# Low-rank adapter branches, causal sigmoid attention and log-domain Sinkhorn mixing

A Trainium2 kernel in raw Bass, and a series of changes to it. Each change is traced through the code, then its result is given.

Setup builds adapter tables in DRAM (`tab_m`, `tab_c`, `tab_lg`, `tab_av`, `tab_t2`) mostly from tensor-engine products staged through views of buffers that the main loops use later: `c_stage` lies in `bt`, `mst` and `c24` in `mbd`, and `ws` in `av` and `soft`. The first loop runs eight bodies of two groups `u`: the tensor engine transposes and multiplies, the scalar engine evaluates a sigmoid through Abs, Exp, Ln and Exp, the vector engine takes the minimum and subtracts, and the pool engine spreads gathered rows and applies the causal mask. Steps of a log-domain normalisation, made of scans, logarithms and exponentials, are interleaved with the bodies of both loops. The last loop sums `ut` by `t2` and `obd` by `av` in banks 4 to 7 of `ps`, the vector engine adds the sums into `xt`, and the sync engine stores the result. Every engine runs its own program, and explicit semaphore counts order all of these steps.

## The inputs

The reference program's inputs, by name, type and shape:

~~~text
x: float32 [128, 64, 1024]
itok_B_3_7: int32 [128]
itok_B_4_50: int32 [128]
L0_cond_A: float32 [8, 1024, 16]
L0_cond_B: float32 [8, 16, 1024]
L0_attn_bv_q: float32 [4, 256]
L0_attn_bv_k: float32 [4, 256]
L0_attn_bv_v: float32 [4, 256]
L0_cond2_A: float32 [64, 1024, 16]
L0_cond2_B: float32 [64, 16, 1024]
L0_ffn_W_res: float32 [16, 1024]
L0_ffn_W_pre: float32 [4, 1024]
L0_ffn_W_post: float32 [4, 1024]
L0_ffn_H_res_base: float32 [4, 4]
L0_ffn_H_pre_base: float32 [4]
L0_ffn_H_post_base: float32 [4]
L0_ffn_gate: float32 [1]
L0_ffn_W_branch: float32 [256, 256]
~~~

## The kernel

This version passes the check below. Parts that the changes do not touch are left out, as marked.

~~~python
from contextlib import ExitStack
import concourse.bass as bass
from concourse import mybir
ALU = mybir.AluOpType
ACT = mybir.ActivationFunctionType
AX = mybir.AxisListType.X
F32 = mybir.dt.float32
I32 = mybir.dt.int32
U32 = mybir.dt.uint32
P = 128
B, T, D = 128, 64, 1024
H, HD, R = 4, 256, 16
NA1, NA2 = 8, 64
NPAIR = B // 2
NGRP = NPAIR // 4
NBODY = NGRP // 2
NCH = D // P
NLG = 24 + R
TAU = 0.1
EPS = 1.1920929e-07
SCALE = 4.0 * float(HD) ** -0.5
CP = 16
NCHAIN = 2
NBATCH = NPAIR // (CP * NCHAIN)
HALF = 50
PER_BODY = 24
BPB = NBODY // NBATCH
C_ID, C_SEL, C_MQ, C_MR, C_M8, C_M4, C_CAU, C_EYE = 0, 128, 192, 194, 196, 204, 208, 272
NCON = 288
def program(nc, io):
    with ExitStack() as ctx:
        def sb(name, shape, dt=F32):
            return ctx.enter_context(nc.sbuf_tensor(name, shape, dt))
        def sem(name, n=None):
            if n is None:
                return ctx.enter_context(nc.semaphore(name))
            return [ctx.enter_context(nc.semaphore(f"{name}{i}")) for i in range(n)]
        tab_m = nc.dram_tensor("tab_m", [NA1 * R, H * R], F32).ap()
        tab_c = nc.dram_tensor("tab_c", [NA1 * R * NA2, H * R], F32).ap()
        tab_lg = nc.dram_tensor("tab_lg", [NA2 * R, NLG], F32).ap()
        tab_av = nc.dram_tensor("tab_av", [NA1 * R, D], F32).ap()
        tab_t2 = nc.dram_tensor("tab_t2", [NA2, P, HD], F32).ap()
# ... lines 43 to 64 left out
        brow = sb("brow", [P, 2, 2, D])
        bt = sb("bt", [P, 2, 2, NCH, P])
        cbuf = sb("cbuf", [P, 8192])
        a2_tab = cbuf[:, :]
        ut = cbuf[:, 0:4096].rearrange("p (u j c) -> p u j c", u=2, j=4)
        t2 = cbuf[:, 4096:8192].rearrange("p (u k c) -> p u k c", u=2, k=8)
        av = sb("av", [P, 2, D])
        soft = sb("soft", [P, 2, 4, H * T])
        prob = sb("prob", [P, 2, 4, H * T])
        c_stage = bt[:, :, :, :, :].rearrange("p u w k c -> p (u w k c)")
        obd = sb("obd", [P, 2, H * P])
        ubuf = sb("ubuf", [P, 2, H * P])
        mbd = sb("mbd", [P, 2, H, P])
        cbd = sb("cbd", [P, 2, H, 4 * R])
        lbd = sb("lbd", [P, 2, 4 * NLG])
        bn1 = sb("bn1", [P, 2, P])
        bn2 = sb("bn2", [P, 2, P])
        xb2 = sb("xb2", [P, 2, P])
        btc = sb("btc", [P, 2, P + T])
# ... lines 84 to 98 left out
        ps = ctx.enter_context(nc.psum_tensor("ps", [P, 8, 512], F32))
# ... lines 100 to 102 left out
        a1t = o_all[:, 12:16, :].rearrange("p g c -> p (g c)")
        wct = ubuf[:, 0, 0:NCH * 24]
        wbr = ubuf[:, 1, :]
        bvt = sb("bvt", [H, 3, HD])
        bst = sb("bst", [H, 3, HD])
        bal = sb("bal", [H, 4])
        vqc = sb("vqc", [P, 2, 2, H])
        mst = mbd[:, 0, :, :]
        c24 = mbd[0:24, :, :, :].rearrange("p u h c -> p (u h c)")
        ws = [av[:, u, :].rearrange("p (j c) -> p j c", j=H) for u in range(2)]
        ws += [soft[:, u, :, :].rearrange("p j c -> p (j c)").rearrange("p (j c) -> p j c", j=H)
               for u in range(2)]
        eps_c = sb("eps_c", [P, 1])
        idx_av = sb("idx_av", [P, 2], U32)
        mout = cbd[:, 0, 0, :]
        lgs = prob[:, 0, :, :].rearrange("p j c -> p (j c)")
        lgo = prob[:, 1, :, :].rearrange("p j c -> p (j c)")
        in_con = sem("in_con"); in_ids = sem("in_ids"); in_a1 = sem("in_a1"); in_b2 = sem("in_b2")
        in_a2 = sem("in_a2"); in_w = sem("in_w"); in_bv = sem("in_bv"); in_h = sem("in_h")
        bind = sem("bind"); bind_t = sem("bind_t"); bind_c = sem("bind_c")
        a1_scaled = sem("a1_scaled"); vrow = sem("vrow"); avt_made = sem("avt_made")
        tm_mm = sem("tm_mm"); tm_mask = sem("tm_mask"); tm_made = sem("tm_made")
        tc_mm = sem("tc_mm"); tc_ev = sem("tc_ev"); tc_out = sem("tc_out")
        tl_mm = sem("tl_mm"); tl_ev = sem("tl_ev"); tl_t = sem("tl_t"); tl_ev2 = sem("tl_ev2")
        tw_mm = sem("tw_mm"); tw_ev = sem("tw_ev")
        tw_out = sem("tw_out", 4)
        tab_out = sem("tab_out"); tg_out = sem("tg_out"); gate_ok = sem("gate_ok")
        gexp = sem("gexp"); link_ok = sem("link_ok"); ix_ok = sem("ix_ok", 2)
        idx_ok = sem("idx_ok"); nx_ok = sem("nx_ok", 2); t2_copy = sem("t2_copy"); zeros_ok = sem("zeros_ok")
        x_in = sem("x_in", 4); b_in = sem("b_in", 2); rows_in = sem("rows_in", 2)
        wt_mm = sem("wt_mm", 2); wt_ok = sem("wt_ok", 2); cp_ok = sem("cp_ok", 2)
        xb_mm = sem("xb_mm", 2); bn_ok = sem("bn_ok", 2);
        bt_ok = sem("bt_ok", 2); q_mm = sem("q_mm", 2); q_ok = sem("q_ok", 2)
        s_mm = sem("s_mm", 2); s_abs = sem("s_abs", 2); s_e = sem("s_e", 2); s_ln = sem("s_ln", 2)
        s_min = sem("s_min", 2); s_exp = sem("s_exp", 2); p_ok = sem("p_ok", 2)
# ... lines 138 to 146 left out
        t2_in = sem("t2_in", 2); av_in = sem("av_in", 2); ob_ok = sem("ob_ok", 2)
        u_ok = sem("u_ok", 2); ut_mm = sem("ut_mm", 2); ut_ok = sem("ut_ok", 2)
        f_mm = sem("f_mm", 4); f_ok = sem("f_ok", 4); out_ok = sem("out_ok", 4)
        def bc(ap, axis, shape):
            return ap.unsqueeze(axis).broadcast_to(shape)
        block = ctx.enter_context(nc.Block())
        @block.sync
        def _(sp):
            sp.dma_start(ids[:, :], io["ids2"].unsqueeze(0)).then_inc(in_ids, 16)
            sp.dma_start(bvt[:, :, :], io["bv"].rearrange("k h c -> h k c")).then_inc(in_bv, 16)
            sp.dma_start(con[:, :], io["con"]).then_inc(in_con, 16)
            sp.dma_start(rowno[:, :], io["rowno"]).then_inc(in_con, 16)
            sp.dma_start(id1r[:, :], io["id1r"]).then_inc(in_con, 16)
            sp.dma_start(id2r[:, :], io["id2r"]).then_inc(in_con, 16)
            sp.dma_start(a1c, io["a1c"]).then_inc(in_a1, 16)
            sp.dma_start(a1t, io["a1t"]).then_inc(in_a1, 16)
            sp.dma_start(b2_tab.rearrange("p (i c) -> p i c", i=NA2),
                         io["b2g"].rearrange("i p c -> p i c")).then_inc(in_b2, 16)
            sp.dma_start(wct, io["wct"]).then_inc(in_w, 16)
            sp.dma_start(wbr.rearrange("p (k c) -> p k c", k=2),
                         io["w_branch"].rearrange("(k p) c -> p k c", p=P)).then_inc(in_w, 16)
            sp.dma_start(a2_tab, io["a2c"]).then_inc(in_a2, 16)
            for k, w in enumerate(("h_res", "h_pre", "h_post")):
                n0, n1 = (0, 16, 20, 24)[k:k + 2]
                sp.dma_start(base24[:, n0:n1], bass.AP(io[w].tensor, 0, [[0, P], [1, n1 - n0]])
                             ).then_inc(in_h, 16)
            sp.dma_start(gate[:, 0:1], bass.AP(io["gate"].tensor, 0, [[0, P], [1, 1]])
                         ).then_inc(in_h, 16)
            sp.wait_ge(avt_made, 2)
            sp.dma_start(tab_av, a1t).then_inc(tab_out, 16)
            sp.wait_ge(tm_made, 1)
            sp.dma_start(tab_m, mout).then_inc(tab_out, 16)
            sp.wait_ge(tc_ev, 16)
            sp.dma_start(tab_c.rearrange("(p i) c -> p (i c)", p=P), c_stage).then_inc(tc_out, 16)
            sp.wait_ge(tl_ev2, 8)
            sp.dma_start(tab_lg.rearrange("(k p) c -> p k c", p=P)[:, :, 0:24],
                         lgo[:, 0:8 * 24].rearrange("p (k c) -> p k c", c=24)).then_inc(tg_out, 16)
            sp.wait_ge(tl_ev, 3)
            gram = tab_lg.rearrange("(i k s r) c -> k s r i c", k=4, s=2, r=R)
            for k in range(4):
                for s in range(2):
                    p0 = (2 * k + s) * R
                    sp.dma_start(gram[k, s, :, :, 24:NLG],
                                 lgs[p0:p0 + R, 0:256].rearrange("p (i s c) -> p s i c", s=2, c=R)
                                 [:, s]).then_inc(tg_out, 16)
            sp.dma_start(tab_t2[:, 0:H * R, :], io["a2t"]).then_inc(t2_copy, 16)
            sp.wait_ge(tc_mm, 16)
            def load_a(body, first=False):
                for u in range(2):
                    if not first:
                        sp.wait_ge(xb_mm[u], 2 * body)
                    for k in range(2):
                        sp.dma_start(xt[:, u, 2 * k:2 * k + 2, :],
                                     io["x"][bass.ds(((body * 2 + u) * 2 + k) * 2, 2)]
                                     .rearrange("n p c -> p n c")).then_inc(x_in[2 * u + k], 16)
            load_a(0, first=True)
# ... lines 203 to 205 left out
            def adapters(u, body):
                return [sp.value_load(ids[0:1, bass.ds((body * 2 + u) * 8 + q, 1)], min_val=0,
                                      max_val=NA2 - 1) for q in range(8)]
            def load_t2(u, i2):
                for q in range(8):
                    sp.dma_start(t2[:, u, q, :],
                                 tab_t2[bass.ds(i2[q], 1)].rearrange("i k c -> (i k) c")
                                 ).then_inc(t2_in[u], 16)
            def load_x(u, body, first=False):
                for k in range(2):
                    if not first:
                        sp.wait_ge(out_ok[2 * u + k], 16 * body)
                    sp.dma_start(xt[:, u, 2 * k:2 * k + 2, :],
                                 io["xrow"][bass.ds(((body * 2 + u) * 2 + k) * 2, 2)]
                                 .rearrange("n p c -> p n c")).then_inc(x_in[2 * u + k], 16)
            def store_c(u, body):
                for k in range(2):
                    for j in (2 * k, 2 * k + 1):
                        sp.wait_ge(f_ok[j], 4 * body + 2 * u + 2)
                    sp.dma_start(io["out"][bass.ds(((body * 2 + u) * 2 + k) * 2, 2)]
                                 .rearrange("n p c -> p n c"),
                                 xt[:, u, 2 * k:2 * k + 2, :]).then_inc(out_ok[2 * u + k], 16)
            for u in range(2):
                sp.wait_ge(xb_mm[u], 2 * NBODY)
                for k in range(2):
                    sp.wait_ge(tw_out[2 * u + k], 16 * 8)
            sp.wait_ge(t2_copy, 16)
            sp.wait_ge(tw_mm, 32)
            for u in range(2):
                load_t2(u, adapters(u, 0))
                load_x(u, 0, first=True)
            with sp.Fori(0, NBODY - 1) as body:
                for u in range(2):
                    i2 = adapters(u, body + 1)
                    store_c(u, body)
# ... lines 241 to 247 left out
        def _(pe):
            pe.wait_ge(in_con, 64)
            pe.wait_ge(bind, 1)
            for w in range(2):
                for k in range(2):
                    mm = pe.transpose(ps[:, 0, (2 * w + k) * H:(2 * w + k + 1) * H],
                                      bst[:, w, k * P:(k + 1) * P], ident[0:H, 0:H])
            mm.then_inc(bind_t, 1)
            for h in range(H):
                mm = pe.matmul(ps[:, 1 + h // 2, (h % 2) * HD:(h % 2 + 1) * HD],
                               ident[0:H, h:h + 1].broadcast_to([H, P]), bst[:, 1, :],
                               start=True, stop=True)
            mm.then_inc(vrow, 1)
            pe.wait_ge(a1_scaled, 2)
            for h in range(H):
                for k in range(2):
                    c = (2 * h + k) * P
                    mm = pe.matmul(ps[:, 3, h * P:(h + 1) * P], a1qk[:, c:c + P], a1c[:, c:c + P],
                                   start=(k == 0), stop=(k == 1))
            mm.then_inc(tm_mm, 1)
            pe.wait_ge(in_b2, 16)
            b2v = b2_tab.rearrange("p (i k r) -> p i k r", i=NA2, k=NCH)
            n = 0
            for half in range(2):
                for h in range(H):
                    for s in range(2):
                        if n >= 4:
                            pe.wait_ge(tc_ev, n - 3)
                        for k in range(2):
                            c = 2 * h + k
                            mm = pe.matmul(ps[:, 4 + n % 4, 0:HD], a1v[:, c * P:(c + 1) * P],
                                           b2v[:, 32 * half + 16 * s:32 * half + 16 * s + 16, c, :],
                                           start=(k == 0), stop=(k == 1))
                        mm.then_inc(tc_mm, 1)
                        n += 1
            pe.wait_ge(in_w, 32)
# ... lines 284 to 286 left out
            for s in range(2):
                for c in range(NCH):
                    mm = pe.matmul(ps[0:24, s, :], wct[:, c * 24:(c + 1) * 24],
                                   a2_tab[:, c * D + s * 512:c * D + (s + 1) * 512],
                                   start=(c == 0), stop=(c == NCH - 1))
                mm.then_inc(tl_mm, 1)
            for i in range(8):
                for c in range(NCH):
                    for k in range(4):
                        a = a2_tab[:, c * D + (4 * i + k) * 2 * R:c * D + (4 * i + k + 1) * 2 * R]
                        mm = pe.matmul(ps[32 * k:32 * k + 32, 2, i * 2 * R:(i + 1) * 2 * R], a, a,
                                       start=(c == 0), stop=(c == NCH - 1))
            mm.then_inc(tl_mm, 1)
            pe.wait_ge(tl_ev, 2)
            for k in range(8):
                mm = pe.matmul(ps[:, 0, k * 24:(k + 1) * 24],
                               c24[:, k * P:(k + 1) * P], ident[0:24, 0:24],
                               start=True, stop=True)
            mm.then_inc(tl_t, 1)
            pe.wait_ge(tc_ev, 16)
            for g in range(8):
                for j in range(H):
# ... lines 309 to 311 left out
                    for k in range(2):
                        c = 2 * j + k
                        mm = pe.matmul(ps[:, 4 + j, 0:HD],
                                       a2_tab[:, c * D + g * P:c * D + (g + 1) * P],
                                       wbr[:, k * HD:(k + 1) * HD], start=(k == 0), stop=(k == 1))
                    mm.then_inc(tw_mm, 1)
            def turn_b(u, body, first=False):
                pe.wait_ge(b_in[u], 32 * (body + 1))
                for w in range(2):
                    for k in range(2):
                        if not (first and u == 0 and w == 0):
                            pe.wait_ge(wt_ok[k], 4 * body + 2 * u + w)
                        for c in range(4):
                            mm = pe.transpose(ps[:, k, c * P:(c + 1) * P],
                                              brow[:, u, w, (4 * k + c) * P:(4 * k + c + 1) * P],
                                              ident)
                        mm.then_inc(wt_mm[k], 1)
            def xb(u, w, body, first=False):
                if w == 0:
# ... lines 331 to 336 left out
                for c in range(NCH):
                    for j in range(4):
                        mm = pe.matmul(ps[32 * j:32 * j + 32, 2 + u, w * P:(w + 1) * P],
                                       bt[:, u, w, c, 32 * j:32 * j + 32],
                                       xt[:, u, j, c * P:(c + 1) * P],
                                       start=(c == 0), stop=(c == NCH - 1))
                mm.then_inc(xb_mm[u], 1)
            def turn(u, body):
                pe.wait_ge(bn_ok[u], 2 * body + 2)
                pe.transpose(ps[:, 2 + u, 256:384], btc[:, u, 0:P], ident)
            def query(u, body):
                pe.wait_ge(cp_ok[u], body + 1)
                pe.wait_ge(bd_ok[u], 3 * body + 1)
                for h in range(H):
                    mm = pe.matmul(ps[:, 2 + u, h * T:(h + 1) * T], mbd[:, u, h, :],
                                   btc[:, u, P:P + T], start=True, stop=True)
                mm.then_inc(q_mm[u], 1)
            def score(u, body, first=False):
                pe.wait_ge(q_ok[u], body + 1)
# ... lines 356 to 377 left out
            def turn2(u, body):
                pe.wait_ge(b2_ok[u], body + 1)
                pe.wait_ge(u2_ok[u], body + 1)
                pe.transpose(ps[:, 2 + u, 320:448], bn2[:, u, :], ident).then_inc(b2t_mm[u], 1)
            def logit(u, body):
                pe.wait_ge(b2t_ok[u], body + 1)
                pe.wait_ge(bd_ok[u], 3 * body + 3)
                pe.matmul(ps[:, 2 + u, 0:4 * NLG], b2t[:, u, :], lbd[:, u, :], start=True,
                          stop=True).then_inc(lg_mm[u], 1)
            def slot(f, b, first=False):
                if f:
                    turn_b(*f, first)
                    xb(f[0], 0, f[1], first)
                if b:
                    attend(*b)
                if f:
                    xb(f[0], 1, f[1])
                if b:
                    cross(*b)
                if f:
                    turn(*f)
                    query(*f)
                if b:
                    turn2(*b)
                if f:
                    score(*f, first)
                if b:
                    logit(*b)
            def body_a(body, first=False, last=False):
                slot((1, body), (0, body), first)
                slot(None if last else (0, body + 1), (1, body))
# ... lines 409 to 416 left out
            def turn_u(u, k, body, first=False):
                for j in (2 * k, 2 * k + 1):
                    n = 4 * u + j
                    pe.wait_ge(u_ok[j % 2], 4 * body + n // 2 + 1)
                    if not (first and n < 2):
                        pe.wait_ge(ut_ok[j % 2], 4 * body + n // 2)
                    for h in range(H):
                        mm = pe.transpose(ps[:, j % 2, h * P:(h + 1) * P],
                                          ubuf[:, j % 2, h * P:(h + 1) * P], ident)
                    mm.then_inc(ut_mm[j % 2], 1)
            def final(u, half, body, first=False):
                if half == 0:
                    pe.wait_ge(t2_in[u], 128 * (body + 1))
                    pe.wait_ge(av_in[u], 16 * (body + 1))
                    pe.wait_ge(ob_ok[u], body + 1)
                for k in range(2):
                    if half == 0:
                        pe.wait_ge(ut_ok[0], 4 * body + 2 * u + k + 1)
                        pe.wait_ge(ut_ok[1], 4 * body + 2 * u + k + 1)
                    for j in (2 * k, 2 * k + 1):
                        if not (first and u == 0 and half == 0):
                            pe.wait_ge(f_ok[j], 4 * body + 2 * u + half)
                        for h in range(2):
                            n = 2 * half + h
                            for q in range(2):
                                pe.matmul(ps[64 * q:64 * q + 64, 4 + j, h * HD:(h + 1) * HD],
                                          ut[:, u, j, n * P + 64 * q:n * P + 64 * q + 64],
                                          t2[:, u, 2 * j + q, :], start=(h == 0), stop=False,
                                          skip_group_check=True)
                    for h in range(2):
                        n = 2 * half + h
                        for j in (2 * k, 2 * k + 1):
                            rows = slice(32 * j, 32 * j + 32)
                            mm = pe.matmul(ps[:, 4 + j, h * HD:(h + 1) * HD],
                                           obd[rows, u, n * P:(n + 1) * P],
                                           av[rows, u, n * HD:(n + 1) * HD], start=False,
                                           stop=True, skip_group_check=True)
                            if h == 1:
                                mm.then_inc(f_mm[j], 1)
            def body_c(body, first=False, last=False):
                final(0, 0, body, first)
                turn_u(1, 0, body)
                final(0, 1, body)
                turn_u(1, 1, body)
                final(1, 0, body)
                if not last:
                    turn_u(0, 0, body + 1)
                final(1, 1, body)
                if not last:
                    turn_u(0, 1, body + 1)
            for u in range(2):
# ... lines 468 to 474 left out
                with pe.Fori(b0 + 1, b0 + BPB - 1) as body:
                    body_c(body)
                body_c(b0 + BPB - 1, last=True)
        @block.scalar
        def _(act):
            act.preload_act_table_set("natural_log_exp_and_others")
            for n in range(16):
                act.wait_ge(tc_mm, n + 1)
                half, h, s = n // 8, (n // 2) % 4, n % 2
                i0 = 32 * half + 16 * s
                dst = c_stage.rearrange("p (i h r) -> p i h r", h=H, r=R)[:, i0:i0 + 16, h, :]
                act.activation(dst, ps[:, 4 + n % 4, 0:HD].rearrange("p (i r) -> p i r", r=R),
                               ACT.Copy).then_inc(tc_ev, 1)
            act.wait_ge(in_h, 64)
            act.activation(gate[:, 1:2], gate[:, 0:1], ACT.Abs).then_inc(gexp, 1)
            act.wait_ge(gexp, 1)
            act.activation(gate[:, 2:3], gate[:, 1:2], ACT.Exp, scale=-1.0).then_inc(gexp, 1)
            act.wait_ge(tm_made, 1)
            for s in range(2):
                act.wait_ge(tl_mm, s + 1)
                act.activation(c24[:, s * 512:(s + 1) * 512], ps[0:24, s, :], ACT.Copy
                               ).then_inc(tl_ev, 1)
            act.wait_ge(tl_mm, 3)
            act.activation(lgs[:, 0:256], ps[:, 2, 0:256], ACT.Copy).then_inc(tl_ev, 1)
            act.wait_ge(tl_t, 1)
            for k in range(8):
                act.activation(lgo[:, k * 24:(k + 1) * 24], ps[:, 0, k * 24:(k + 1) * 24],
                               ACT.Copy).then_inc(tl_ev2, 1)
            aw = tab_t2.rearrange("i (w j r) c -> w i j r c", w=2, j=H)[1]
            for g in range(8):
                if g >= 4:
                    act.wait_ge(tw_out[g % 4], 16 * 4)
                for j in range(H):
                    act.wait_ge(tw_mm, 4 * g + j + 1)
                    act.activation(ws[g % 4][:, j, :], ps[:, 4 + j, 0:HD], ACT.Copy
                                   ).then_inc(tw_ev, 1)
                for j in range(H):
                    act.wait_ge(tw_ev, 4 * g + j + 1)
                    act.dma_start(aw[8 * g:8 * g + 8, j], ws[g % 4][:, j, :]
                                  ).then_inc(tw_out[g % 4], 16)
            def copy_b(u, w, body, first=False):
                act.wait_ge(wt_mm[0], 4 * body + 2 * u + w + 1)
                if not first:
                    act.wait_ge(xb_mm[u], 2 * body)
                act.activation(bt[:, u, w, 0:4, :], ps[:, 0, :].rearrange(
                    "p (k c) -> p k c", k=4), ACT.Copy).then_inc(wt_ok[0], 1)
            def turned(u, body, first=False):
                act.wait_ge(q_mm[u], body + 1)
                if not first:
                    act.wait_ge(o_mm[u], 4 * body)
                act.activation(bn1[:, u, :], ps[:, 2 + u, 256:384], ACT.Copy).then_inc(bt_ok[u], 1)
            def query(u, body):
                act.wait_ge(q_mm[u], body + 1)
                act.activation(qt[:, u, :], ps[:, 2 + u, 0:256], ACT.Copy).then_inc(q_ok[u], 1)
            def sigmoid(u, k, body):
                act.wait_ge(s_mm[u], 4 * body + 2 * k + 2)
                w = soft[:, u, 2 * k:2 * k + 2, :]
                e = 2 * body + k + 1
                act.activation(w, ps[:, 4 + 2 * k:6 + 2 * k, 0:H * T], ACT.Abs).then_inc(s_abs[u], 1)
                act.wait_ge(s_abs[u], e)
                act.activation(w, w, ACT.Exp, scale=-1.0).then_inc(s_e[u], 1)
                act.wait_ge(s_e[u], e)
                act.activation(w, w, ACT.Ln, bias=1.0).then_inc(s_ln[u], 1)
            def weight(u, k, body):
                e = 2 * body + k + 1
                act.wait_ge(s_min[u], e)
                w = prob[:, u, 2 * k:2 * k + 2, :]
                act.activation(w, w, ACT.Exp).then_inc(s_exp[u], 1)
            def keep_o(u, body):
                act.wait_ge(o_mm[u], 4 * body + 4)
                act.wait_ge(obd_ok[u], body + 1)
                act.activation(o_all[:, bass.ds(2 * body + u, 1), :],
                               ps[:, 2 + u, 0:H * T].unsqueeze(1), ACT.Copy).then_inc(oc_ok[u], 1)
            def turned2(u, body):
                act.wait_ge(b2t_mm[u], body + 1)
                act.activation(b2t[:, u, :], ps[:, 2 + u, 320:448], ACT.Copy).then_inc(b2t_ok[u], 1)
            def sums(c):
                return st[:, c, :].rearrange("p (t j k) -> p t j k", j=4, k=4)[:, :, :, 3]
            def k_ratio(c, n, batch):
                act.wait_ge(k_dif[c], batch * 99 + n + 1)
                act.activation(rho[:, c, :].rearrange("p (t i j) -> p t i j", i=4, j=4)[:, :, :, 1:4],
                               dif[:, c, 0:3 * CP].rearrange("p (t j) -> p t j", j=3)
                               .unsqueeze(2).broadcast_to([P, CP, 4, 3]), ACT.Exp
                               ).then_inc(k_rho[c], 1)
            def k_steps(m0, m1, nb, batch):
                for m in range(m0, m1):
                    for c in range(NCHAIN):
                        act.wait_ge(k_sum[c], batch * 99 + nb + m + 1)
                        act.activation((lcol if m % 2 == 0 else lrow)[:, c, :]
                                       .rearrange("p (t j) -> p t j", j=4), sums(c), ACT.Ln
                                       ).then_inc(k_ln[c], 1)
                    for c in range(NCHAIN):
                        k_ratio(c, nb + m, batch)
            def k_matrix(c, done):
                z = zz[:, c, :].rearrange("p (t i j) -> p t j i", i=4, j=4)
                act.activation(kc[:, c, :].rearrange("p (t j i) -> p t j i", i=4, j=4), z, ACT.Exp)
                act.activation(kr[:, c, :], zz[:, c, :], ACT.Exp).then_inc(done[c], 1)
# ... lines 572 to 606 left out
            def slot(f, b, first=False, k=lambda m0, m1: None):
                if b:
                    sigmoid(b[0], 0, b[1])
                k(0, 1)
                if f:
                    copy_b(f[0], 0, f[1], first)
                k(1, 2)
                if b:
                    sigmoid(b[0], 1, b[1])
                k(2, 3)
                if f:
                    copy_b(f[0], 1, f[1], first)
                k(3, 4)
                if b:
                    weight(b[0], 0, b[1])
                k(4, 5)
                if b:
                    weight(b[0], 1, b[1])
                k(5, 8)
                if b:
                    keep_o(*b)
                k(8, 10)
                if f:
                    query(*f)
                    turned(*f, first)
                k(10, 11)
                if b:
                    turned2(*b)
                k(11, 12)
            def body_a(body, nb=None, batch=0, first=False, last=False):
                def k(n):
                    if nb is None:
                        return lambda m0, m1: None
                    return lambda m0, m1: k_steps(n + m0, n + m1, nb, batch)
                slot((1, body), (0, body), first, k(0))
                slot(None if last else (0, body + 1), (1, body), False, k(12))
            def turned_u(u, j, body, first=False):
                b, n = j % 2, 4 * u + j
                act.wait_ge(ut_mm[b], 4 * body + n // 2 + 1)
                if not first:
                    act.wait_ge(f_mm[j], 4 * body + 2 * u - 2)
                act.activation(ut[:, u, j, :], ps[:, b, :], ACT.Copy).then_inc(ut_ok[b], 1)
            def body_c(body, nb=None, batch=0, first=False, last=False):
                for n in range(8):
                    if n < 4:
                        turned_u(1, n, body, first)
                    elif not last:
                        turned_u(0, n - 4, body + 1)
                    if nb is not None:
                        k_steps(3 * n, 3 * n + 3, nb, batch)
            act.wait_ge(tc_out, 16)
            for k in range(4):
                act.wait_ge(tw_out[k], 16 * 8)
            slot((0, 0), None, first=True)
            body_a(0, first=True)
            with act.Fori(1, BPB) as i:
                body_a(i)
            k_start(0)
            with act.Fori(0, 2) as i:
                body_a(BPB + i, 1 + i * PER_BODY, 0)
            k_middle(0)
            for i in range(2):
# ... lines 669 to 683 left out
        def _(dve):
# ... lines 685 to 688 left out
            def link(ins):
                n_link[0] += 1
                ins.then_inc(link_ok, 1)
                dve.wait_ge(link_ok, n_link[0])
# ... lines 693 to 728 left out
            dve.tensor_reduce(mout.rearrange("p (h r) -> p h r", h=H),
                              mst.rearrange("p h (i r) -> p h r i", r=R), AX, ALU.add
                              ).then_inc(tm_made, 1)
            idx_m, idx_c, idx_l = (idx[:, :, k] for k in range(3))
            link(dve.scalar_tensor_tensor(out=idx_m, in0=id1r[:, :], scalar=float(R),
# ... lines 734 to 755 left out
            def copy_b(u, w, body, first=False):
                dve.wait_ge(wt_mm[1], 4 * body + 2 * u + w + 1)
                if not first:
                    dve.wait_ge(xb_mm[u], 2 * body)
                dve.tensor_copy(bt[:, u, w, 4:8, :], ps[:, 1, :].rearrange(
                    "p (k c) -> p k c", k=4)).then_inc(wt_ok[1], 1)
# ... lines 762 to 773 left out
            def minus(u, k, body):
                dve.wait_ge(s_ln[u], 2 * body + k + 1)
                dve.scalar_tensor_tensor(out=prob[:, u, 2 * k:2 * k + 2, :],
                                         in0=ps[:, 4 + 2 * k:6 + 2 * k, 0:H * T], scalar=0.0,
                                         in1=soft[:, u, 2 * k:2 * k + 2, :], op0=ALU.min,
                                         op1=ALU.subtract).then_inc(s_min[u], 1)
# ... lines 780 to 806 left out
            def k_diff(c, n, batch, row):
                dve.wait_ge(k_ln[c], batch * 99 + n + 1)
                src = (lrow if row else lcol)[:, c, :].rearrange("p (t j) -> p t j", j=4)
                dve.tensor_tensor(dif[:, c, 0:3 * CP].rearrange("p (t j) -> p t j", j=3),
                                  src[:, :, 1:4], src[:, :, 0:3], ALU.subtract
                                  ).then_inc(k_dif[c], 1)
            def k_scan(c, n, batch, row):
                dve.wait_ge(k_rho[c], batch * 99 + n)
                dve.tensor_tensor_scan(st[:, c, :], rho[:, c, :], (kr if row else kc)[:, c, :],
                                       0.0, ALU.mult, ALU.add).then_inc(k_sum[c], 1)
            def k_steps(m0, m1, nb, batch):
                for m in range(m0, m1):
                    for c in range(NCHAIN):
                        k_scan(c, nb + m, batch, m % 2 == 1)
                    for c in range(NCHAIN):
                        k_diff(c, nb + m, batch, m % 2 == 1)
# ... lines 823 to 929 left out
            def slot(f, b, first=False, k=lambda m0, m1: None):
                k(0, 1)
                if f:
                    copy_b(f[0], 0, f[1], first)
                k(1, 2)
                if b:
                    minus(b[0], 0, b[1])
                k(2, 3)
                if f:
                    copy_b(f[0], 1, f[1], first)
                k(3, 4)
                if b:
                    minus(b[0], 1, b[1])
                k(4, 7)
                if b:
                    diag_o(*b)
                k(7, 9)
                if f:
                    split(*f, first)
                k(9, 10)
                if b:
                    u2(*b)
                k(10, 12)
                if b:
                    logits(*b, first)
            def body_a(body, nb=None, batch=0, first=False, last=False):
                def k(n):
                    if nb is None:
                        return lambda m0, m1: None
                    return lambda m0, m1: k_steps(n + m0, n + m1, nb, batch)
                slot((1, body), (0, body), first, k(0))
                slot(None if last else (0, body + 1), (1, body), False, k(12))
            def add(u, half, j, body):
                dve.wait_ge(f_mm[j], 4 * body + 2 * u + half + 1)
                if half == 0:
                    dve.wait_ge(x_in[2 * u + j // 2], 16 * (NBODY + body + 1))
                v = xt[:, u, j, half * 512:(half + 1) * 512]
                dve.tensor_tensor(v, v, ps[:, 4 + j, :], ALU.add).then_inc(f_ok[j], 1)
            def body_c(body, nb=None, batch=0):
                for n in range(16):
                    add(n // 8, n // 4 % 2, n % 4, body)
                    if nb is not None:
                        k_steps(3 * n // 2, 3 * (n + 1) // 2, nb, batch)
            dve.wait_ge(tc_out, 16)
            slot((0, 0), None, first=True)
            body_a(0, first=True)
            with dve.Fori(1, BPB) as i:
                body_a(i)
            k_start(0)
            with dve.Fori(0, 2) as i:
                body_a(BPB + i, 1 + i * PER_BODY, 0)
            k_middle(0)
            for i in range(2):
# ... lines 983 to 994 left out
        def _(pool):
            def fetch_b(u):
                for w, src in enumerate(("b1r", "b2r")):
                    pool.indirect_dma_start(
                        brow[:, u, w, :], None, io[src],
                        bass.IndirectOffsetOnAxis(idx_now[:, u, 2 * w:2 * w + 1], 0)
                        ).then_inc(b_in[u], 16)
            def fetch_rows(u):
                for k, (dst, tab) in enumerate(((m_g, tab_m), (c_g, tab_c), (lg_g, tab_lg))):
                    pool.indirect_dma_start(dst[:, u, :], None, tab,
                                            bass.IndirectOffsetOnAxis(idx_now[:, u, k:k + 1], 0)
                                            ).then_inc(rows_in[u], 16)
            pool.wait_ge(idx_ok, 2)
            for u in range(2):
                pool.tensor_copy(idx_now[:, u, :], idx[:, u, :]).then_inc(nx_ok[u], 1)
                pool.wait_ge(nx_ok[u], 1)
                fetch_b(u)
            pool.wait_ge(tab_out, 32)
            pool.wait_ge(tc_out, 16)
            pool.wait_ge(tg_out, 144)
            fetch_rows(0)
            fetch_rows(1)
            m8 = con[:, C_M8:C_M8 + 8]
            m4 = con[:, C_M4:C_M4 + 4]
            def spread_m(u, body, first=False):
                pool.wait_ge(rows_in[u], 48 * (body + 1))
                if not first:
                    pool.wait_ge(q_mm[u], body)
                pool.tensor_tensor(mbd[:, u, :, :].rearrange("p h (k r) -> p h k r", r=R),
# ... lines 1024 to 1027 left out
            def spread_cl(u, body, first=False):
                if not first:
                    pool.wait_ge(c_mm[u], body)
                pool.tensor_tensor(cbd[:, u, :, :].rearrange("p h (j r) -> p h j r", r=R),
# ... lines 1032 to 1034 left out
                                   ALU.mult).then_inc(bd_ok[u], 1)
                if not first:
                    pool.wait_ge(lg_mm[u], body)
                pool.tensor_tensor(lbd[:, u, :].rearrange("p (j c) -> p j c", c=NLG),
                                   bc(lg_g[:, u, :], 1, [P, 4, NLG]),
                                   bc(m4, 2, [P, 4, NLG]), ALU.mult).then_inc(bd_ok[u], 1)
            def mask(u, k, body):
                pool.wait_ge(s_exp[u], 2 * body + k + 1)
                v = prob[:, u, 2 * k:2 * k + 2, :].rearrange("p j (h t) -> p (j h) t", h=H)
                pool.tensor_tensor(v, v, bc(con[:, C_CAU:C_CAU + T], 1, [P, 2 * H, T]), ALU.mult
                                   ).then_inc(p_ok[u], 1)
# ... lines 1046 to 1053 left out
            def slot(f, b, first=False, fetch=True):
                if f:
                    spread_m(*f, first)
                    spread_cl(*f, first)
                    if fetch:
                        next_rows(*f, first)
                if b:
                    mask(b[0], 0, b[1])
                    mask(b[0], 1, b[1])
                if f and fetch:
                    fetch_b(f[0])
                    fetch_rows(f[0])
            def body_a(body, first=False, last=False, next_last=False):
                slot((1, body), (0, body), first, fetch=not last)
                slot(None if last else (0, body + 1), (1, body), fetch=not next_last)
# ... lines 1069 to 1074 left out
            def attn_rows(u, body, first=False):
                g = bass.ds(2 * body + u, 1)
                if not first:
                    pool.wait_ge(f_mm[3], 4 * body + 2 * u - 2)
                    pool.wait_ge(av_in[u], 16 * body)
                pool.tensor_copy(idx_av[:, u:u + 1], idx[:, g, 0]).then_inc(ix_ok[u], 1)
                pool.wait_ge(ix_ok[u], body + 1)
                pool.tensor_tensor(obd[:, u, :].rearrange("p (h q t) -> p h q t", h=H, q=2),
                                   bc(o_all[:, g, :].rearrange("p g (h t) -> p (g h) t", h=H), 2,
                                      [P, H, 2, T]),
                                   con[:, C_MR:C_MR + 2].unsqueeze(1).unsqueeze(3)
                                   .broadcast_to([P, H, 2, T]), ALU.mult).then_inc(ob_ok[u], 1)
                pool.indirect_dma_start(av[:, u, :], None, tab_av,
                                        bass.IndirectOffsetOnAxis(idx_av[:, u:u + 1], 0)
                                        ).then_inc(av_in[u], 16)
            def spread_u2(u, j, body, first=False):
                b, n = j % 2, 4 * u + j
                pair = bass.ds((2 * body + u) * 4 + j, 1)
                if not (first and n < 2):
                    pool.wait_ge(ut_mm[b], 4 * body + n // 2)
                pool.tensor_tensor(ubuf[:, b, :].rearrange("p (k r) -> p k r", r=R),
# ... lines 1096 to 1099 left out
            def rows_and_u(u, body, first=False):
                for j in range(4):
                    spread_u2(u, j, body, first)
                attn_rows(u, body, first)
            def body_c(body, first=False, last=False):
                rows_and_u(1, body, first)
                if not last:
                    rows_and_u(0, body + 1)
            for u in range(2):
                pool.wait_ge(c_mm[u], NBODY)
                pool.wait_ge(oc_ok[u], NBODY)
                pool.wait_ge(u2_ok[u], NBODY)
                for k in range(2):
                    pool.wait_ge(tw_out[2 * u + k], 16 * 8)
            for batch in range(NBATCH):
                for c in range(NCHAIN):
                    pool.wait_ge(d_ok[c], 2 * (batch + 1))
                b0, first = batch * BPB, batch == 0
                rows_and_u(0, b0, first)
                body_c(b0, first)
                with pool.Fori(b0 + 1, b0 + BPB - 1) as body:
                    body_c(body)
                body_c(b0 + BPB - 1, last=True)
# ... lines 1123 to 1137 left out
def kernel(**inputs):
# ... lines 1139 to 1145 left out
    i1, i2 = v["itok_B_3_7"], v["itok_B_4_50"]
    def rows(i):
        return np.repeat(i.reshape(NGRP, 8).T, R, axis=0)
    def by_channel(w):
        return w.reshape(w.shape[0], R, NCH, P).transpose(0, 3, 2, 1)
# ... lines 1151 to 1168 left out
    io = {k: nc.dram_tensor(f"in_{k}", a.shape, mybir.dt.from_np(a.dtype), kind="ExternalInput").ap()
          for k, a in arrays.items()}
    io["out"] = nc.dram_tensor("out", (NPAIR, P, D), F32, kind="ExternalOutput").ap()
# ... lines 1172 to 1175 left out
~~~

## The check

Each version is built for the chip and then run in the instruction-level simulator with its race detector on. The run must end, and the outputs must be finite and agree with the reference within bounds. A version can fail by a data race (a PSUM bank conflict among them), a semaphore race, a deadlock, NaN or inf, wrong values, a read of memory that it has not written, or a refusal by the build. The simulator fills memory that was never written with NaN and refuses most reads of bytes that still belong to an earlier tile.

## Change 1, to the kernel above

~~~diff
--- before.py
+++ after.py
@@ -503,7 +503,7 @@
             aw = tab_t2.rearrange("i (w j r) c -> w i j r c", w=2, j=H)[1]
             for g in range(8):
                 if g >= 4:
-                    act.wait_ge(tw_out[g % 4], 16 * 4)
+                    act.wait_ge(tw_out[g % 2], 16 * 4 * (g // 2 - 1))
                 for j in range(H):
                     act.wait_ge(tw_mm, 4 * g + j + 1)
                     act.activation(ws[g % 4][:, j, :], ps[:, 4 + j, 0:HD], ACT.Copy
~~~

This change makes the scalar engine, before refilling a `ws` slot for `g >= 4`, wait on `tw_out[g % 2]` at `16 * 4 * (g // 2 - 1)` instead of on `tw_out[g % 4]` at `16 * 4`. Two things are to be checked: whether each wait is met by stores issued before it, and whether it ensures that the stores of group `g - 4` have finished reading `ws[g % 4]`.

Group `g` issues four stores with `.then_inc(tw_out[g % 4], 16)`, so `tw_out[0]` gets 64 from group 0 and 64 from group 4, and `tw_out[1]` the same from groups 1 and 5. The waits ask for 64 on each at `g = 4` and `g = 5`, and for 128 on each at `g = 6` and `g = 7`. Each value is all that has been issued on that semaphore so far, so only the full set of earlier stores meets it.

At `g = 4` and `g = 5` these are the readers of `ws[0]` and `ws[1]`. At `g = 6` the count shows groups 0 and 4, while group 2 read `ws[2]`. All the stores have one shape and one queue, hence the same DMA engines. The Trainium skill, "DMA: Bandwidth & Descriptors", states that an engine consumes its ring in order and that its semaphore write lands after all its earlier writes. Group 4 was issued after group 2, so its full count shows group 2 finished. Group 5 shows the same for group 3.

Verdict: it passes the check.

Result: the version passed the check.

## Change 2, to the kernel above

~~~diff
--- before.py
+++ after.py
@@ -429,30 +429,29 @@
                     pe.wait_ge(t2_in[u], 128 * (body + 1))
                     pe.wait_ge(av_in[u], 16 * (body + 1))
                     pe.wait_ge(ob_ok[u], body + 1)
-                for k in range(2):
-                    if half == 0:
-                        pe.wait_ge(ut_ok[0], 4 * body + 2 * u + k + 1)
-                        pe.wait_ge(ut_ok[1], 4 * body + 2 * u + k + 1)
-                    for j in (2 * k, 2 * k + 1):
-                        if not (first and u == 0 and half == 0):
-                            pe.wait_ge(f_ok[j], 4 * body + 2 * u + half)
-                        for h in range(2):
-                            n = 2 * half + h
-                            for q in range(2):
-                                pe.matmul(ps[64 * q:64 * q + 64, 4 + j, h * HD:(h + 1) * HD],
-                                          ut[:, u, j, n * P + 64 * q:n * P + 64 * q + 64],
-                                          t2[:, u, 2 * j + q, :], start=(h == 0), stop=False,
-                                          skip_group_check=True)
+                for j in range(4):
+                    if half == 0 and j < 2:
+                        pe.wait_ge(ut_ok[0], 4 * body + 2 * u + j + 1)
+                        pe.wait_ge(ut_ok[1], 4 * body + 2 * u + j + 1)
+                    if not (first and u == 0 and half == 0):
+                        pe.wait_ge(f_ok[j], 4 * body + 2 * u + half)
                     for h in range(2):
                         n = 2 * half + h
-                        for j in (2 * k, 2 * k + 1):
-                            rows = slice(32 * j, 32 * j + 32)
-                            mm = pe.matmul(ps[:, 4 + j, h * HD:(h + 1) * HD],
-                                           obd[rows, u, n * P:(n + 1) * P],
-                                           av[rows, u, n * HD:(n + 1) * HD], start=False,
-                                           stop=True, skip_group_check=True)
-                            if h == 1:
-                                mm.then_inc(f_mm[j], 1)
+                        for q in range(2):
+                            pe.matmul(ps[64 * q:64 * q + 64, 4 + j, h * HD:(h + 1) * HD],
+                                      ut[:, u, j, n * P + 64 * q:n * P + 64 * q + 64],
+                                      t2[:, u, 2 * j + q, :], start=(h == 0), stop=False,
+                                      skip_group_check=True)
+                for h in range(2):
+                    n = 2 * half + h
+                    for j in range(4):
+                        rows = slice(32 * j, 32 * j + 32)
+                        mm = pe.matmul(ps[:, 4 + j, h * HD:(h + 1) * HD],
+                                       obd[rows, u, n * P:(n + 1) * P],
+                                       av[rows, u, n * HD:(n + 1) * HD], start=False,
+                                       stop=True, skip_group_check=True)
+                        if h == 1:
+                            mm.then_inc(f_mm[j], 1)
             def body_c(body, first=False, last=False):
                 final(0, 0, body, first)
                 turn_u(1, 0, body)
~~~

This change makes `final` issue the `ut` by `t2` matmuls of all four `j` first, then the `obd` by `av` matmuls of all four, instead of working in pairs. Two things are to be checked: whether the four sums open at once in banks `4 + j` of `ps` keep their partial values, and whether the regrouped `ut_ok` and `f_ok` waits cover every access without forming a cycle.

For each `j` the `ut` by `t2` matmuls write bank `4 + j`. With `h == 0`, `start=True` clears the bits of partitions 0 to 63 for `q = 0` and of 64 to 127 for `q = 1`; `h == 1` finds columns 256 to 511 clear and overwrites them. The `obd` by `av` matmuls have `start=False` and add. The Trainium skill, "PSUM — Partial Sum Buffer", confines a clear to the bank and quadrants written, so the four sums, each in its own bank, keep their values.

Except in the first `final` of the run, `f_ok[j]` is awaited before the first write of each bank, and it counts the adds of the previous `final`, whose `f_mm` increments are already issued. `ut_ok` covers `ut` 0 and 1 at `j = 0`, and 2 and 3 at `j = 1`, ahead of their use. In `body_c` both `turn_u(1, k)` calls precede `final(1, 0)`, and of `f_mm` `turned_u` asks only for the count of the last `final(u, 1)`. The `k_steps` ahead of `turned_u(1, 3)` and `turned_u(0, 3)` end with steps 8 and 20, which the vector engine reaches after adds of `final(0, 1)` and `final(1, 1)`, both issued before the `final` that waits for those copies. So no wait needs later work. `f_mm[3]` is still the last increment, which `attn_rows` relies on.

Verdict: it passes the check.

Result: the version passed the check.

## Change 3, on top of change 2

This one passes the check and is taken as given; some later changes start from it.

~~~diff
--- before.py
+++ after.py
@@ -71,7 +71,7 @@
         av = sb("av", [P, 2, D])
         soft = sb("soft", [P, 2, 4, H * T])
         prob = sb("prob", [P, 2, 4, H * T])
-        c_stage = bt[:, :, :, :, :].rearrange("p u w k c -> p (u w k c)")
+        c_stage = soft[:, :, :, :].rearrange("p u j c -> p (u j c)")
         obd = sb("obd", [P, 2, H * P])
         ubuf = sb("ubuf", [P, 2, H * P])
         mbd = sb("mbd", [P, 2, H, P])
@@ -109,9 +109,7 @@
         vqc = sb("vqc", [P, 2, 2, H])
         mst = mbd[:, 0, :, :]
         c24 = mbd[0:24, :, :, :].rearrange("p u h c -> p (u h c)")
-        ws = [av[:, u, :].rearrange("p (j c) -> p j c", j=H) for u in range(2)]
-        ws += [soft[:, u, :, :].rearrange("p j c -> p (j c)").rearrange("p (j c) -> p j c", j=H)
-               for u in range(2)]
+        ws = av[:, :, :].rearrange("p u (j c) -> p u j c", j=H)
         eps_c = sb("eps_c", [P, 1])
         idx_av = sb("idx_av", [P, 2], U32)
         mout = cbd[:, 0, 0, :]
@@ -125,7 +123,7 @@
         tc_mm = sem("tc_mm"); tc_ev = sem("tc_ev"); tc_out = sem("tc_out")
         tl_mm = sem("tl_mm"); tl_ev = sem("tl_ev"); tl_t = sem("tl_t"); tl_ev2 = sem("tl_ev2")
         tw_mm = sem("tw_mm"); tw_ev = sem("tw_ev")
-        tw_out = sem("tw_out", 4)
+        tw_out = sem("tw_out", 2)
         tab_out = sem("tab_out"); tg_out = sem("tg_out"); gate_ok = sem("gate_ok")
         gexp = sem("gexp"); link_ok = sem("link_ok"); ix_ok = sem("ix_ok", 2)
         idx_ok = sem("idx_ok"); nx_ok = sem("nx_ok", 2); t2_copy = sem("t2_copy"); zeros_ok = sem("zeros_ok")
@@ -172,12 +170,16 @@
                              ).then_inc(in_h, 16)
             sp.dma_start(gate[:, 0:1], bass.AP(io["gate"].tensor, 0, [[0, P], [1, 1]])
                          ).then_inc(in_h, 16)
+            sp.dma_start(tab_t2[:, 0:H * R, :], io["a2t"]).then_inc(t2_copy, 16)
             sp.wait_ge(avt_made, 2)
             sp.dma_start(tab_av, a1t).then_inc(tab_out, 16)
             sp.wait_ge(tm_made, 1)
             sp.dma_start(tab_m, mout).then_inc(tab_out, 16)
-            sp.wait_ge(tc_ev, 16)
-            sp.dma_start(tab_c.rearrange("(p i) c -> p (i c)", p=P), c_stage).then_inc(tc_out, 16)
+            for k in range(2):
+                sp.wait_ge(tc_ev, 8 * (k + 1))
+                sp.dma_start(tab_c.rearrange("(p i) c -> p i c", p=P)[:, 32 * k:32 * k + 32, :],
+                             c_stage.rearrange("p (i c) -> p i c", c=H * R)).then_inc(tc_out, 16)
+                sp.wait_ge(tc_out, 16 * (k + 1))
             sp.wait_ge(tl_ev2, 8)
             sp.dma_start(tab_lg.rearrange("(k p) c -> p k c", p=P)[:, :, 0:24],
                          lgo[:, 0:8 * 24].rearrange("p (k c) -> p k c", c=24)).then_inc(tg_out, 16)
@@ -227,8 +229,7 @@
                                  xt[:, u, 2 * k:2 * k + 2, :]).then_inc(out_ok[2 * u + k], 16)
             for u in range(2):
                 sp.wait_ge(xb_mm[u], 2 * NBODY)
-                for k in range(2):
-                    sp.wait_ge(tw_out[2 * u + k], 16 * 8)
+                sp.wait_ge(tw_out[u], 16 * 16)
             sp.wait_ge(t2_copy, 16)
             sp.wait_ge(tw_mm, 32)
             for u in range(2):
@@ -480,15 +481,15 @@
             for n in range(16):
                 act.wait_ge(tc_mm, n + 1)
                 half, h, s = n // 8, (n // 2) % 4, n % 2
-                i0 = 32 * half + 16 * s
-                dst = c_stage.rearrange("p (i h r) -> p i h r", h=H, r=R)[:, i0:i0 + 16, h, :]
+                if n == 8:
+                    act.wait_ge(tc_out, 16)
+                dst = c_stage.rearrange("p (i h r) -> p i h r", h=H, r=R)[:, 16 * s:16 * s + 16, h, :]
                 act.activation(dst, ps[:, 4 + n % 4, 0:HD].rearrange("p (i r) -> p i r", r=R),
                                ACT.Copy).then_inc(tc_ev, 1)
             act.wait_ge(in_h, 64)
             act.activation(gate[:, 1:2], gate[:, 0:1], ACT.Abs).then_inc(gexp, 1)
             act.wait_ge(gexp, 1)
             act.activation(gate[:, 2:3], gate[:, 1:2], ACT.Exp, scale=-1.0).then_inc(gexp, 1)
-            act.wait_ge(tm_made, 1)
             for s in range(2):
                 act.wait_ge(tl_mm, s + 1)
                 act.activation(c24[:, s * 512:(s + 1) * 512], ps[0:24, s, :], ACT.Copy
@@ -501,16 +502,16 @@
                                ACT.Copy).then_inc(tl_ev2, 1)
             aw = tab_t2.rearrange("i (w j r) c -> w i j r c", w=2, j=H)[1]
             for g in range(8):
-                if g >= 4:
-                    act.wait_ge(tw_out[g % 4], 16 * 4)
+                if g >= 2:
+                    act.wait_ge(tw_out[g % 2], 16 * 4 * (g // 2))
                 for j in range(H):
                     act.wait_ge(tw_mm, 4 * g + j + 1)
-                    act.activation(ws[g % 4][:, j, :], ps[:, 4 + j, 0:HD], ACT.Copy
+                    act.activation(ws[:, g % 2, j, :], ps[:, 4 + j, 0:HD], ACT.Copy
                                    ).then_inc(tw_ev, 1)
                 for j in range(H):
                     act.wait_ge(tw_ev, 4 * g + j + 1)
-                    act.dma_start(aw[8 * g:8 * g + 8, j], ws[g % 4][:, j, :]
-                                  ).then_inc(tw_out[g % 4], 16)
+                    act.dma_start(aw[8 * g:8 * g + 8, j], ws[:, g % 2, j, :]
+                                  ).then_inc(tw_out[g % 2], 16)
             def copy_b(u, w, body, first=False):
                 act.wait_ge(wt_mm[0], 4 * body + 2 * u + w + 1)
                 if not first:
@@ -653,9 +654,6 @@
                         turned_u(0, n - 4, body + 1)
                     if nb is not None:
                         k_steps(3 * n, 3 * n + 3, nb, batch)
-            act.wait_ge(tc_out, 16)
-            for k in range(4):
-                act.wait_ge(tw_out[k], 16 * 8)
             slot((0, 0), None, first=True)
             body_a(0, first=True)
             with act.Fori(1, BPB) as i:
@@ -969,7 +967,6 @@
                     add(n // 8, n // 4 % 2, n % 4, body)
                     if nb is not None:
                         k_steps(3 * n // 2, 3 * (n + 1) // 2, nb, batch)
-            dve.wait_ge(tc_out, 16)
             slot((0, 0), None, first=True)
             body_a(0, first=True)
             with dve.Fori(1, BPB) as i:
@@ -1009,7 +1006,7 @@
                 pool.wait_ge(nx_ok[u], 1)
                 fetch_b(u)
             pool.wait_ge(tab_out, 32)
-            pool.wait_ge(tc_out, 16)
+            pool.wait_ge(tc_out, 32)
             pool.wait_ge(tg_out, 144)
             fetch_rows(0)
             fetch_rows(1)
@@ -1108,8 +1105,7 @@
                 pool.wait_ge(c_mm[u], NBODY)
                 pool.wait_ge(oc_ok[u], NBODY)
                 pool.wait_ge(u2_ok[u], NBODY)
-                for k in range(2):
-                    pool.wait_ge(tw_out[2 * u + k], 16 * 8)
+                pool.wait_ge(tw_out[u], 16 * 16)
             for batch in range(NBATCH):
                 for c in range(NCHAIN):
                     pool.wait_ge(d_ok[c], 2 * (batch + 1))
~~~

## Change 4, on top of change 3

~~~diff
--- before.py
+++ after.py
@@ -191,7 +191,6 @@
                     sp.dma_start(gram[k, s, :, :, 24:NLG],
                                  lgs[p0:p0 + R, 0:256].rearrange("p (i s c) -> p s i c", s=2, c=R)
                                  [:, s]).then_inc(tg_out, 16)
-            sp.dma_start(tab_t2[:, 0:H * R, :], io["a2t"]).then_inc(t2_copy, 16)
             sp.wait_ge(tc_mm, 16)
             def load_a(body, first=False):
                 for u in range(2):
~~~

This change removes the later of the two copies of `io["a2t"]` into `tab_t2[:, 0:H * R, :]`, leaving the one issued before the `avt_made` wait. Two things are to be checked: whether the remaining copy brings `t2_copy` to 16 with its data landed before `load_t2` reads `tab_t2`, and whether that copy touches no bytes of `tab_t2` that the `aw` stores write.

The remaining `sp.dma_start(tab_t2[:, 0:H * R, :], io["a2t"]).then_inc(t2_copy, 16)` stands before `sp.wait_ge(avt_made, 2)`. Its source is declared `ExternalInput`, so nothing in the kernel has to fill it first. One copy gives exactly 16, which is what `sp.wait_ge(t2_copy, 16)` asks for, and the full 16 of a DMA is reached only when all of its data has landed. The sync engine passes that wait before it issues the first `load_t2(u, adapters(u, 0))`, so the copied rows are in place.

`tab_t2` has 128 rows per adapter. The copy writes rows 0 to 63, since `H * R` is 64. `aw` splits the rows by `w=2` and takes index 1, rows 64 to 127, and `aw[8 * g:8 * g + 8, j]` stays inside them. The two writers share no byte and need no order between them. The upper rows that `load_t2` also reads are covered by `sp.wait_ge(tw_out[u], 16 * 16)`: four groups of four stores of 16 on each semaphore.

Verdict: it passes the check.

Result: the version passed the check.

## Change 5, to the kernel above

~~~diff
--- before.py
+++ after.py
@@ -489,7 +489,6 @@
             act.activation(gate[:, 1:2], gate[:, 0:1], ACT.Abs).then_inc(gexp, 1)
             act.wait_ge(gexp, 1)
             act.activation(gate[:, 2:3], gate[:, 1:2], ACT.Exp, scale=-1.0).then_inc(gexp, 1)
-            act.wait_ge(tm_made, 1)
             for s in range(2):
                 act.wait_ge(tl_mm, s + 1)
                 act.activation(c24[:, s * 512:(s + 1) * 512], ps[0:24, s, :], ACT.Copy
~~~

This change removes the scalar engine's wait on `tm_made` before it copies `ps[0:24, s, :]` into `c24`. Two things are to be checked: whether some remaining chain of waits orders the first write of `c24` after the vector engine's `tensor_reduce` has read `mst`, which shares `mbd`, and whether any other scalar-engine step relied on `tm_made` for its order.

`c24` is `mbd[0:24, :, :, :]` and `mst` is `mbd[:, 0, :, :]`. The copy with `s = 0` fills columns 0 to 511 of `c24`, which are the first 24 partitions of `mst`. The vector engine's `tensor_reduce` reads all of `mst` into `mout` and then raises `tm_made`. Before that copy the scalar engine now waits only on `tc_mm`, `in_h`, `gexp` and `tl_mm`. The printed tensor-engine waits ahead of `tl_mm` are `in_con`, `bind`, `a1_scaled`, `in_b2`, `tc_ev` and `in_w`. None of these is raised by the reduction. `sp.wait_ge(tm_made, 1)` remains, but nothing that the sync engine issues after it is awaited on this path. The copy may therefore overwrite `mst` while the reduction still reads it.

The copy with `s = 1` writes `mbd[0:24, 1, :, :]`, outside `mst`. The later setup copies of the scalar engine write `lgs` and `lgo` in `prob` and `ws` in `av` and `soft`, none of which is in `mbd`. The store of `mout` has the sync engine's own wait. Of the printed steps only the first write of `c24` is seen to lose its order, and that is enough to corrupt `tab_m`.

Verdict: it fails with a data race.

Result: the version failed with a data race.

~~~text
RaceCondition: Single-core race (core 0)
WRITE(mbd) without proper synchronization with prior op READ(mbd) which is DVE instruction #22, but this WRITE is only synchronized with DVE instructions through #20.
Prior Instruction I-5464 : DVE TensorReduce wait:S[link_ok]>=11 out=[dt.float32@cbd_set:[[512, 128], [1, 64]]] in=[dt.float32@mbd_set:[[1024, 128], [128, 4], [1, 16], [16, 8]]] op=AluOpType.add axis=AxisListType.X  update:S[tm_made]++1
Current Instruction I-3213 : ACT Activation wait:S[tl_mm]>=1 out=[dt.float32@mbd_set:[[1024, 24], [1, 512]]] in=[dt.float32@ps_set:[[4096, 24], [1, 512]], 0, 1, 0] func=ActivationFunctionType.Copy  update:S[tl_ev]++1
~~~

## Change 6, on top of change 3

~~~diff
--- before.py
+++ after.py
@@ -191,7 +191,6 @@
                     sp.dma_start(gram[k, s, :, :, 24:NLG],
                                  lgs[p0:p0 + R, 0:256].rearrange("p (i s c) -> p s i c", s=2, c=R)
                                  [:, s]).then_inc(tg_out, 16)
-            sp.dma_start(tab_t2[:, 0:H * R, :], io["a2t"]).then_inc(t2_copy, 16)
             sp.wait_ge(tc_mm, 16)
             def load_a(body, first=False):
                 for u in range(2):
@@ -490,6 +489,7 @@
             act.activation(gate[:, 1:2], gate[:, 0:1], ACT.Abs).then_inc(gexp, 1)
             act.wait_ge(gexp, 1)
             act.activation(gate[:, 2:3], gate[:, 1:2], ACT.Exp, scale=-1.0).then_inc(gexp, 1)
+            act.wait_ge(tm_made, 1)
             for s in range(2):
                 act.wait_ge(tl_mm, s + 1)
                 act.activation(c24[:, s * 512:(s + 1) * 512], ps[0:24, s, :], ACT.Copy
~~~

This change removes the later copy of `io["a2t"]` into `tab_t2` and puts back the scalar engine's wait on `tm_made` before the writes of `c24`. Two things are to be checked: whether the one remaining copy brings `t2_copy` to 16 with its data landed before `load_t2` reads, and whether `tm_made` can reach 1 without work that the scalar engine issues after that wait.

Only the copy ahead of `sp.wait_ge(avt_made, 2)` now raises `t2_copy`, once, by 16. Its source `io["a2t"]` is an `ExternalInput`, and the `aw` stores write rows 64 to 127 of each adapter while the copy writes rows 0 to 63. `sp.wait_ge(t2_copy, 16)` asks for the whole increment, which a DMA completes only when all its data has landed, and it stands in the sync engine's program before `load_t2`. The reads therefore find the copied rows.

`tm_made` is raised by the vector engine's `tensor_reduce`. Earlier in its own program, at `n == 8`, the scalar engine passes `act.wait_ge(tc_out, 16)`. The store that gives those 16 is issued by the sync engine after `sp.wait_ge(tm_made, 1)` and `tc_ev` 8, and the scalar engine's copies `n = 0` to `n = 7` supply that 8. When the scalar engine arrives at its own `tm_made` wait, the semaphore already holds 1. Nothing issued after that wait is needed, so it closes no circle, and `c24` is written after `mst` was read.

Verdict: it passes the check.

Result: the version passed the check.
